# A change to a kernel

A Trainium2 kernel in raw Bass. Each change is traced through the code before it is run; then its result is given, and at the end why.

## The inputs

The reference program's inputs, by name, type and shape:

~~~text
x: float32 [8, 256, 256]
ctx_1024: float32 [8, 256, 256]
L0_attn_weight_q: float32 [256, 256]
L0_attn_weight_k: float32 [256, 256]
L0_attn_weight_v: float32 [256, 256]
L0_attn_theta: float32 [256]
L0_xattn_wq: float32 [256, 256]
L0_xattn_bq: float32 [256]
L0_xattn_wk: float32 [256, 256]
L0_xattn_bk: float32 [256]
L0_xattn_wv: float32 [256, 256]
L0_xattn_bv: float32 [256]
L0_xattn_wo: float32 [256, 256]
L0_xattn_bo: float32 [256]
L0_ffn_gate_w: float32 [16, 256]
L0_ffn_w1: float32 [16, 256, 1024]
L0_ffn_w2: float32 [16, 1024, 256]
~~~

## The kernel

This version passes the check below. Parts that the changes do not touch are left out, as marked.

~~~python
from contextlib import ExitStack
import concourse.bass as bass
from concourse import mybir
ALU = mybir.AluOpType
ACT = mybir.ActivationFunctionType
AX = mybir.AxisListType.X
F32 = mybir.dt.float32
BF16 = mybir.dt.bfloat16
F32R = mybir.dt.float32r
U32 = mybir.dt.uint32
P = 128
B, S, D = 8, 256, 256
KD = D // P
TOK = B * S
NT = TOK // P
PAIRS = B // 2
PT = 2 * S
TPP = PT // P
H, DH = 16, 16
HG = P // DH
G = H // HG
STACKED = 16 * 2 * G * 6
U = 4
NU = H // U
PARTS = 3
PASSES = ((0, 0), (1, 0), (0, 1))
COMBOS = ((0, 0), (0, 1), (1, 0), (1, 1), (0, 2), (2, 0))
KS = len(COMBOS) * DH
KM = KS + 2
VW = 32
E, F = 16, 1024
FT = F // P
CAP = int(1.25 * TOK / E)
HALF = CAP // 2
SLOTS = E * CAP
REC = D + 4
FAR = float(1 << 20)
EPS = 1e-5
NEG = -1e30
WR = 4
C_ID, C_DECAY, C_MASK, C_BEFORE, C_IOTA, C_TOK = 0, 128, 384, 512, 640, 656
C_END = C_TOK + NT
def decoder_layer(nc, x, ctx_in, wq1, wk1, wv1, theta, wq, bq, wk, bk, wv, bv, wo, bo,
                  gate_w, w1, w2, consts, out):
    slots = nc.dram_tensor("slots", (SLOTS, REC), F32, kind="Internal").ap()
    x_v = x.rearrange("b s d -> (b s) d").rearrange("(t p) d -> p t d", p=P)
    ctx_v = ctx_in.rearrange("b s d -> (b s) d").rearrange("(t p) d -> p t d", p=P)
    out_rows = out.rearrange("b s d -> (b s) d")
    with ExitStack() as stack:
        def sb(name, shape, dt=F32):
            return stack.enter_context(nc.sbuf_tensor(name, shape, dt))
        def sem(name):
            return stack.enter_context(nc.semaphore(name))
        bank = [stack.enter_context(nc.psum_tensor(f"bank{i}", [P, 512], F32))[:] for i in range(8)]
        pair = bank[5].rearrange("p (q c) -> p q c", q=2)
        half_bank = (bank[5], bank[1])
        SCORE_BANK = (bank[0], bank[1], bank[6])
# ... lines 58 to 64 left out
        ones_b = sb("ones_b", [P, P], BF16)
# ... lines 66 to 77 left out
        turn = sb("turn", [P, KD])
# ... lines 79 to 95 left out
            def again(word):
                at[0] = word
# ... lines 98 to 118 left out
        va = cut([2, TPP, H, VW])
# ... lines 120 to 123 left out
        wqk1T = cut([2, KD, D])
# ... lines 125 to 128 left out
        xs = sb("xs", [P, NT, D])
# ... lines 130 to 142 left out
        with ExitStack() as early:
            def pair_of_parts(name, width):
                return tuple(early.enter_context(nc.sbuf_tensor(f"{name}_{part}", [P, KD, width], F32R))[:]
                             for part in ("high", "low"))
# ... lines 147 to 169 left out
        def late_rows(b):
            return xn2[:, b % 2, 0:2, :]
        def late_place(b):
            return xn2[:, b % 2, 2:4, 0:CAP]
        cst_in, wa_in, wb_in, sm_in = sem("cst_in"), sem("wa_in"), sem("wb_in"), sem("sm_in")
        x_in = [sem(f"x_in{p}") for p in range(PAIRS)]
# ... lines 176 to 184 left out
        id_in, wv_in, th_in = sem("id_in"), sem("wv_in"), sem("th_in")
        blank_ok, half_ok, ones_ok, cast_ok, turn_ok = (sem("blank_ok"), sem("half_ok"), sem("ones_ok"),
                                                        sem("cast_ok"), sem("turn_ok"))
        wT_pe, wT_ok, gram_pe, gram_ok = sem("wT_pe"), sem("wT_ok"), sem("gram_pe"), sem("gram_ok")
        dve_c, pool_c, act_c = sem("dve_c"), sem("pool_c"), sem("act_c")
        stat1, rstd1, xn1_ok = sem("stat1"), sem("rstd1"), sem("xn1_ok")
        stat2, rstd2, xn2_ok = sem("stat2"), sem("rstd2"), sem("xn2_ok")
        t1_pe, whole1_ok, high1_ok, low1_ok = sem("t1_pe"), sem("whole1_ok"), sem("high1_ok"), sem("low1_ok")
        gram_low_ok, wv1_high_ok, wv1_low_ok = sem("gram_low_ok"), sem("wv1_high_ok"), sem("wv1_low_ok")
        u_pe, u_act, u_dve = sem("u_pe"), sem("u_act"), sem("u_dve")
# ... lines 195 to 197 left out
        rest_ok = sem("rest_ok")
        s_pe, s_max, m_pe, m_ok = sem("s_pe"), sem("s_max"), sem("m_pe"), sem("m_ok")
        st_pe, exp_ok, sel_ok, pv_pe, ot_ok = sem("st_pe"), sem("exp_ok"), sem("sel_ok"), sem("pv_pe"), sem("ot_ok")
        e1_pe, on_ok, e2_pe, oT2_ok, e3_pe, x3_ok = (sem("e1_pe"), sem("on_ok"), sem("e2_pe"), sem("oT2_ok"),
                                                     sem("e3_pe"), sem("x3_ok"))
        rstd3, rows3_ok, e4_pe, x3T_ok, e5_pe = sem("rstd3"), sem("rows3_ok"), sem("e4_pe"), sem("x3T_ok"), sem("e5_pe")
        iota_ok, late_ok, place_ok = sem("iota_ok"), sem("late_ok"), sem("place_ok")
        h2_pe, hT2_ok, h3_pe, hrow_ok = sem("h2_pe"), sem("hT2_ok"), sem("h3_pe"), sem("hrow_ok")
        h4_pe, hx3T_ok, h5_pe = sem("h4_pe"), sem("hx3T_ok"), sem("h5_pe")
        centred_ok, gwT_pe, gwT_ok, bias_ok = sem("centred_ok"), sem("gwT_pe"), sem("gwT_ok"), sem("bias_ok")
        seen_ok, kone_in, perm_ok = sem("seen_ok"), sem("kone_in"), sem("perm_ok")
        hot_ok, gexp_ok, e6_pe, slot_ok = sem("hot_ok"), sem("gexp_ok"), sem("e6_pe"), sem("slot_ok")
        xdn_ok, xdT_pe, xdT_ok = sem("xdn_ok"), sem("xdT_pe"), sem("xdT_ok")
        h_pe, h_act, h_dve, y_pe, yT_ok = sem("h_pe"), sem("h_act"), sem("h_dve"), sem("y_pe"), sem("yT_ok")
        z_pe, yo_ok = sem("z_pe"), sem("yo_ok")
        block = stack.enter_context(nc.Block())
        def piece_bank(p, i):
            return bank[7] if p else bank[2 + i % 2]
        def kt(w):
            return w.rearrange("(k p) n -> p k n", p=P)
        @block.sync
        def _(sp):
            sp.dma_start(xs[:, 0:TPP, :], x_v[:, 0:TPP, :]).then_inc(x_in[0], 16)
            sp.dma_start(wqk1[:, 1], kt(wk1)).then_inc(wa_in, 16)
            sp.dma_start(cst[:, C_DECAY:C_END], consts[:, C_DECAY:C_END]).then_inc(cst_in, 16)
            sp.dma_start(wv1_s[:], kt(wv1)).then_inc(wv_in, 16)
            sp.dma_start(gw_s[:], gate_w).then_inc(wv_in, 16)
            with nc.allow_non_contiguous_dma(reason="256 numbers, one a partition"):
                for i, w in ((1, bq), (2, bk)):
                    for g in range(G):
                        sp.dma_start(cols[:, i, g:g + 1], w[g * P:(g + 1) * P].rearrange("(h d) -> d h", h=HG)
                                     ).then_inc(sm_in, 16)
            for p in range(1, PAIRS):
                sp.dma_start(xs[:, TPP * p:TPP * (p + 1), :], x_v[:, TPP * p:TPP * (p + 1), :]).then_inc(x_in[p], 16)
            for w_s, w in ((wq_s, wq), (wk_s, wk), (wv_s, wv), (wo_s, wo)):
                sp.dma_start(w_s[:], kt(w)).then_inc(wb_in, 16)
            sp.dma_start(bv_s[:], bv.rearrange("(a n) -> a n", a=1).to_broadcast((P, D))).then_inc(wb_in, 16)
            sp.dma_start(bo_s[:], bo.rearrange("(a n) -> a n", a=1).to_broadcast((P, D))).then_inc(wb_in, 16)
            sp.dma_start(cx[:], ctx_v[:, 0:TPP, :]).then_inc(c_in[0], 16)
            sp.wait_ge(ones_ok, 1)
            for r in range(2):
                sp.dma_start(kst[KS + r:KS + r + 1].rearrange("r a h t -> r (a h t)"), ones_b[:]).then_inc(kone_in, 16)
            sp.wait_ge(blank_ok, 2)
            sp.dma_start(slots.rearrange("(p j) r -> p j r", p=P),
                         blank[:].rearrange("p (a r) -> p a r", a=1).to_broadcast((P, SLOTS // P, REC))
                         ).then_inc(blank_out, 16)
            def load_w(e):
                s = e % WR
                if e == 1:
                    sp.wait_ge(pv_pe, NU * B)
                elif e in (2, 3):
                    sp.wait_ge(st_pe, 3 * NU * B)
                elif e >= WR:
                    sp.wait_ge(h_pe, 3 * (e - WR + 1))
                sp.dma_start(w1_s[s], w1[e].rearrange("(k p) f -> p k f", p=P)).then_inc(w1_in[s], 16)
                if e >= WR:
                    sp.wait_ge(y_pe, e - WR + 1)
                sp.dma_start(w2_s[s], w2[e].rearrange("(j p) d -> p j d", p=P)).then_inc(w2_in[s], 16)
            def project(p, i):
                if i == 4 and p + 1 < PAIRS:
                    sp.wait_ge(pj_pe, 10 * p + 4)
                    sp.dma_start(cx[:], ctx_v[:, TPP * (p + 1):TPP * (p + 2), :]).then_inc(c_in[p + 1], 16)
# ... lines 260 to 273 left out
            def max_rows(b):
                sp.wait_ge(m_ok, b + 1)
                for r in range(2):
                    sp.dma_start(qst[KS + r:KS + r + 1, (b // 2) % 2, :, (b % 2) * S:(b % 2 + 1) * S], mrow[:, r, :]
                                 ).then_inc(max_in[b % 2], 16)
            def visit(b, v):
                if v == 3:
                    if b == B - 1:
                        load_w(1)
                    sp.wait_ge(x3_ok, b + 1)
                    sp.dma_start(out_rows[b * S:(b + 1) * S, :].rearrange("(q p) d -> p q d", p=P), rec[:, b % 2, :, 0:D]
                                 ).then_inc(row_out[b % 2], 16)
# ... lines 286 to 301 left out
            def load_x(e):
                if e >= 3:
                    sp.wait_ge(final_out[(e - 3) % 2], 32 * ((e - 3) // 2 + 1))
                sp.dma_start(xd[:, e % 3], slots[e * CAP:(e + 1) * CAP, :].rearrange("(j p) r -> p j r", p=HALF)
                             ).then_inc(xd_in[e % 3], 16)
# ... lines 307 to 318 left out
        def _(pool):
            chain = [0]
            def link(ins):
                chain[0] += 1
                ins.then_inc(pool_c, 1)
                pool.wait_ge(pool_c, chain[0])
            pool.memset(blank[:, 0:D + 3], 0.0).then_inc(blank_ok, 1)
            pool.memset(blank[:, D + 3:REC].bitcast(U32), int(FAR)).then_inc(blank_ok, 1)
            pool.memset(mhalf[:], -0.5).then_inc(half_ok, 1)
            pool.memset(ones_b[:], 1.0).then_inc(ones_ok, 1)
            pool.memset(seen[:, 0, :], 0.0).then_inc(ones_ok, 1)
            pool.wait_ge(half_ok, 1)
            def reciprocal_deviation(dst, var, n):
                link(pool.tensor_scalar(vare[:, 0:n], var, EPS, None, ALU.add))
                return pool.tensor_tensor(dst, vare[:, 0:n], mhalf[:, 0:n], ALU.pow)
            def norm1(p):
                pool.wait_ge(stat1, TPP * (p + 1))
                reciprocal_deviation(rstd[:, 0, TPP * p:TPP * (p + 1)], mv[:, 0, TPP * p:TPP * (p + 1), 1], TPP
                                     ).then_inc(rstd1, 1)
                pool.wait_ge(rstd1, p + 1)
            def norm2(p):
                pool.wait_ge(stat2, TPP * (p + 1))
                reciprocal_deviation(rstd[:, 1, TPP * p:TPP * (p + 1)], mv[:, 1, TPP * p:TPP * (p + 1), 1], TPP
                                     ).then_inc(rstd2, 1)
                pool.wait_ge(rstd2, p + 1)
            def bias_residual(p):
                for i in range(TPP):
                    bias_tile(p, i)
            def bias_tile(p, i):
                pool.wait_ge(xn2_ok, TPP * p + i + 1)
                pool.tensor_tensor(xs[:, TPP * p + i, :], xs[:, TPP * p + i, :], bo_s[:], ALU.add
                                       ).then_inc(xb_ok, 1)
            norm1(0)
            pool.wait_ge(cst_in, 16)
            pool.wait_ge(wv_in, 16 * 2)
            pool.wait_ge(wv1_high_ok, 1)
            pool.tensor_tensor(wv1_parts[1], wv1_s[:], wv1_parts[0].bitcast(F32), ALU.subtract).then_inc(wv1_low_ok, 1)
            va_heads = va.rearrange("p a t h w -> p (a t h) w")
            pool.memset(va_heads[:, :, DH + 1:VW], 0.0).then_inc(ones_ok, 1)
            pool.memset(va_heads[:, :, DH:DH + 1], 1.0).then_inc(ones_ok, 1)
            def retention(p):
                for k in range(KD):
                    pool.wait_ge(low1_ok, 2 * p + k + 1)
                    pool.tensor_tensor(xT[:, k, :], xT_parts[0][:, k, :].bitcast(F32),
                                       xT_parts[1][:, k, :].bitcast(F32), ALU.add).then_inc(whole1_ok, 1)
                if p + 1 < PAIRS:
                    norm1(p + 1)
                if p >= 1:
                    norm2(p - 1)
                if p == 0:
                    pool.wait_ge(wb_in, 16 * 6)
                    for w_to, w_of in ((wq_p, wq_s), (wk_p, wk_s)):
                        for k in range(KD):
                            for g in range(G):
                                pool.tensor_copy(w_to[:, k, g], w_of[:, k, g * P:(g + 1) * P].rearrange(
                                    "p (h d) -> p d h", h=HG)).then_inc(perm_ok, 1)
                if 1 <= p <= 2:
                    bias_residual(p - 1)
            def rest(p, n):
                which, g = n // 2, n % 2
                pool.wait_ge(pj_act, 8 * p + 5 + n)
                pool.tensor_tensor(qk[:, g, :], qk[:, g, :], parts[:, which, g, 0, :], ALU.subtract
                                   ).then_inc(rest_ok, 1)
            def select(b, u, j):
                n = 3 * (NU * b + u) + j
                pool.wait_ge(exp_ok, n + 1)
                heads = U if j == 0 else 2
                view = pT[:, n % 6, :].rearrange("p (h q) -> p h q", h=heads)[:, :, 0:P]
                pool.affine_select(out=view, in_=view, compare_op=ALU.is_ge, fill=0.0, base=0,
                                   pattern=[[0, heads], [1, P]], channel_multiplier=-1).then_inc(sel_ok, 1)
            def norm3(b):
                pool.wait_ge(x3_ok, b + 1)
                link(pool.tensor_scalar(var3[:], rec[:, b % 2, :, D + 1:D + 2], EPS, None, ALU.add))
                pool.tensor_tensor(rec[:, b % 2, :, D + 1:D + 2], var3[:],
                                   mhalf[:, 0:2].rearrange("p (q a) -> p q a", a=1), ALU.pow).then_inc(rstd3, 1)
                if b >= LATE:
                    pool.wait_ge(rstd3, b + 1)
                    pool.wait_ge(pj_pe, 10 * (PAIRS - 2 + b % 2) + 2)
                    for q in range(2):
                        pool.tensor_scalar(late_rows(b)[:, q, :], rec[:, b % 2, q, 0:D], rec[:, b % 2, q, D:D + 1],
                                           rec[:, b % 2, q, D + 1:D + 2], ALU.subtract, ALU.mult).then_inc(late_ok, 1)
            def scatter(b):
                pool.wait_ge(slot_ok, b + 1)
                if b == 0:
                    pool.wait_ge(blank_out, 16)
                if b == LATE:
                    pool.wait_ge(xd_in[0], 16)
                for q in range(2):
                    t = 2 * b + q
                    pool.indirect_dma_start(
                        out=slots, out_offset=bass.IndirectOffsetOnAxis(ap=slot_u[:, t:t + 1], axis=0),
                        in_=rec[:, b % 2, q, :], in_offset=None, bounds_check=SLOTS - 1, oob_is_err=False
                    ).then_inc(scattered[b % 2], 16)
# ... lines 412 to 436 left out
            for e in range(E):
                pool.wait_ge(yo_ok, e + 1)
                for j in range(2):
                    pool.indirect_dma_start(
                        out=out_rows, out_offset=bass.IndirectOffsetOnAxis(
                            ap=xd[:, e % 3, j, D + 3:REC].bitcast(U32), axis=0),
                        in_=yo[:, e % 2, j, :], in_offset=None, bounds_check=TOK - 1, oob_is_err=False
                    ).then_inc(final_out[e % 2], 16)
            pool.wait_ge(final_out[0], 32 * (E // 2))
            pool.wait_ge(final_out[1], 32 * (E // 2))
        @block.scalar
        def _(act):
            chain = [0]
            def link(ins):
                chain[0] += 1
                ins.then_inc(act_c, 1)
                act.wait_ge(act_c, chain[0])
            def copy(dst, src):
                return act.activation(dst, src, ACT.Copy)
            act.dma_start(cst[:, 0:P], consts[:, 0:P]).then_inc(id_in, 16)
            act.dma_start(wqk1[:, 0], kt(wq1)).then_inc(wa_in, 16)
            with nc.allow_non_contiguous_dma(reason="256 numbers, one a partition"):
                act.dma_start(cols[:, 0, :], theta.rearrange("(k p) -> p k", p=P)).then_inc(th_in, 16)
            act.wait_ge(th_in, 16)
            act.activation(turn[:], cols[:, 0, :], ACT.Exp, scale=0.0).then_inc(turn_ok, 1)
            act.wait_ge(wv_in, 16 * 2)
            copy(wv1_parts[0], wv1_s[:]).then_inc(wv1_high_ok, 1)
            def retention(p):
                act.wait_ge(t1_pe, 2 * p + 1)
                copy(xT_parts[0][:, 0, :], bank[0]).then_inc(high1_ok, 1)
                act.wait_ge(t1_pe, 2 * p + 2)
                copy(xT_parts[0][:, 1, :], bank[1]).then_inc(high1_ok, 1)
                if p == 0:
                    for g in range(KD):
                        act.wait_ge(gram_pe, g + 1)
                        copy(gram_parts[0][:, g, :], bank[4 + g][:, 0:D]).then_inc(gram_ok, 1)
                act.wait_ge(u_pe, 2 * p + 1)
                copy(uT[:, 0, :], bank[0]).then_inc(u_act, 1)
                act.wait_ge(v_pe, 2 * p + 1)
                copy(v1[:, 0:2, :].rearrange("p t d -> p (t d)"), bank[4]).then_inc(v_act, 1)
            def project(p, i):
                if i >= 8:
                    return
                act.wait_ge(pj_pe, 10 * p + i + 1)
                if i < 4:
                    dst = (xT, cT)[i // 2][:, i % 2, :]
                    copy(dst, piece_bank(p, i)).then_inc(pj_act, 1)
                else:
                    which, g = (i - 4) // 2, i % 2
                    n = (2 * p + which) * G + g
                    if n >= G:
                        act.wait_ge(split_ok, n - G + 1)
                    if p >= 1:
                        act.wait_ge(stack_in[p - 1], STACKED)
                    if p == 0 and i == 4:
                        act.wait_ge(sm_in, 16 * 2 * G)
                    link(act.activation(qk[:, g, :], piece_bank(p, i), ACT.Identity,
                                        bias=cols[:, 1 + which, g:g + 1]))
                    act.activation(parts[:, which, g, 0, :], piece_bank(p, i), ACT.Identity,
                                   bias=cols[:, 1 + which, g:g + 1]).then_inc(pj_act, 1)
            def exps(b, u, j):
                n = 3 * (NU * b + u) + j
                act.wait_ge(st_pe, n + 1)
                if n >= 6:
                    act.wait_ge(pv_pe, (n - 6) // 3 + 1)
                act.activation(pT[:, n % 6, :], bank[2 + n % 2], ACT.Exp, scale=1.0 / D ** 0.5).then_inc(exp_ok, 1)
            def heads_out(b, u):
                n = NU * b + u
                act.wait_ge(pv_pe, n + 1)
                if b >= 2:
                    act.wait_ge(e1_pe, 2 * (b - 1))
                copy(oT[:, b % 2, u, :], bank[4][:, 0:S]).then_inc(ot_ok, 1)
            def visit(b, v):
                if v == 1:
                    act.wait_ge(e2_pe, b + 1)
                    copy(oT2[:].rearrange("p q k t -> p q (k t)"), pair[:, :, 0:D]).then_inc(oT2_ok, 1)
                if v == 3:
                    act.wait_ge(e4_pe, b + 1)
                    copy(x3T[:].rearrange("p q k t -> p q (k t)"), pair[:, :, 0:D]).then_inc(x3T_ok, 1)
                if v == 4:
                    act.wait_ge(bias_ok, b + 1)
# ... lines 518 to 543 left out
            for q in range(2):
                act.wait_ge(h2_pe, q + 1)
                copy(oT2[:, q].rearrange("p k t -> p (k t)"), half_bank[q][:, 0:D]).then_inc(hT2_ok, 1)
            for q in range(2):
                act.wait_ge(h4_pe, q + 1)
                copy(x3T[:, q].rearrange("p k t -> p (k t)"), half_bank[q][:, 0:D]).then_inc(hx3T_ok, 1)
            visit(B - 1, 4)
            def turned(e):
                act.wait_ge(xdT_pe, e + 1)
                copy(xdT.rearrange("p k c -> p (k c)"), bank[0][:, 0:KD * CAP]).then_inc(xdT_ok, 1)
            turned(0)
            for e in range(E):
                for i in (0, 2):
                    act.wait_ge(h_pe, 3 * e + i + 1)
                    n = 3 if i == 0 else 2
                    act.activation(hT[:, 3 * i:3 * i + n, :].rearrange("p f c -> p (f c)"),
                                   bank[1 + i][:, 0:n * CAP], ACT.Relu).then_inc(h_act, 1)
                if e + 1 < E:
                    turned(e + 1)
                act.wait_ge(y_pe, e + 1)
                copy(yT.rearrange("p k c -> p (k c)"), bank[4][:, 0:KD * CAP]).then_inc(yT_ok, 1)
        @block.vector
        def _(dve):
            chain = [0]
            def link(ins):
                chain[0] += 1
                ins.then_inc(dve_c, 1)
                dve.wait_ge(dve_c, chain[0])
            def stats1(p):
                dve.wait_ge(x_in[p], 16)
                for i in range(TPP):
                    dve.bn_stats(stats[:, i, :], xs[:, TPP * p + i, :]).then_inc(dve_c, 1)
                chain[0] += TPP
                dve.wait_ge(dve_c, chain[0])
                for i in range(TPP):
                    dve.bn_aggr(mv[:, 0, TPP * p + i, :], stats[:, i, :]).then_inc(stat1, 1)
                dve.wait_ge(stat1, TPP * (p + 1))
            def apply1(p):
                dve.wait_ge(rstd1, p + 1)
                for i in range(TPP):
                    t = TPP * p + i
                    last = dve.tensor_scalar(xn1[:, i, :], xs[:, t, :], mv[:, 0, t, 0:1], rstd[:, 0, t:t + 1],
                                             ALU.subtract, ALU.mult)
                last.then_inc(xn1_ok, 1)
            def stats2(p):
                for i in range(TPP):
                    dve.bn_stats(stats[:, i, :], xs[:, TPP * p + i, :]).then_inc(dve_c, 1)
                chain[0] += TPP
                dve.wait_ge(dve_c, chain[0])
                for i in range(TPP):
                    dve.bn_aggr(mv[:, 1, TPP * p + i, :], stats[:, i, :]).then_inc(stat2, 1)
                dve.wait_ge(stat2, TPP * (p + 1))
            def apply2(p, i):
                dve.wait_ge(rstd2, p + 1)
                if p >= 2:
                    dve.wait_ge(pj_pe, 10 * (p - 2) + 2)
                t = TPP * p + i
                dve.tensor_scalar(xn2[:, p % 2, i, :], xs[:, t, :], mv[:, 1, t, 0:1], rstd[:, 1, t:t + 1],
                                  ALU.subtract, ALU.mult).then_inc(xn2_ok, 1)
            stats1(0)
            dve.wait_ge(cst_in, 16)
            dve.wait_ge(id_in, 16)
            dve.tensor_copy(ident_b[:], ident).then_inc(cast_ok, 1)
            dve.tensor_copy(before_b[:], cst[:, C_BEFORE:C_BEFORE + P]).then_inc(cast_ok, 1)
            for i in range(4):
                dve.tensor_copy(mask_b[:, i * P:(i + 1) * P], cst[:, C_MASK:C_MASK + P]).then_inc(cast_ok, 1)
            apply1(0)
            dve.wait_ge(turn_ok, 1)
            for i in range(4):
                dve.wait_ge(wT_pe, i + 1)
                dve.tensor_scalar(wqk1T[:, i // 2, i % 2, :], bank[4 + i][:, 0:D], turn[:, i % 2:i % 2 + 1], None,
                                  ALU.mult).then_inc(wT_ok, 1)
            def residual1(p):
                for i in range(TPP):
                    dve.wait_ge(o1_pe, TPP * p + 2 * (i // 2) + 2)
                    t = TPP * p + i
                    dve.tensor_tensor(xs[:, t, :], xs[:, t, :], bank[2 + i // 2][:, (i % 2) * D:(i % 2 + 1) * D],
                                      ALU.add).then_inc(x1_ok, 1)
                dve.wait_ge(x1_ok, TPP * (p + 1))
            def decayed(p):
                for i in range(2):
                    dve.wait_ge(s1_pe, 2 * p + i + 1)
                    dve.tensor_tensor(pr[:, i, 0:2 * P], bank[6 + i][:, 0:2 * P], decay, ALU.mult).then_inc(pr_ok, 1)
                    dve.tensor_tensor(pr[:, i, 2 * P:3 * P], bank[6 + i][:, 2 * P:3 * P], decay[:, 0:P],
                                      ALU.mult).then_inc(pr_ok, 1)
            def centre_gates():
                dve.wait_ge(wv_in, 16 * 2)
                link(dve.bn_stats(gw_st[:], gw_s[:]))
                link(dve.bn_aggr(gw_mv[:], gw_st[:]))
                dve.tensor_scalar(gw_c[:], gw_s[:], gw_mv[:, 0:1], None, ALU.subtract).then_inc(centred_ok, 1)
            def retention(p):
                for k in range(KD):
                    dve.wait_ge(high1_ok, 2 * p + k + 1)
                    dve.tensor_tensor(xT_parts[1][:, k, :], bank[k], xT_parts[0][:, k, :].bitcast(F32),
                                      ALU.subtract).then_inc(low1_ok, 1)
                if p == 0:
                    for g in range(KD):
                        dve.wait_ge(gram_ok, g + 1)
                        dve.tensor_tensor(gram_parts[1][:, g, :], bank[4 + g][:, 0:D], gram_parts[0][:, g, :].bitcast(F32),
                                          ALU.subtract).then_inc(gram_low_ok, 1)
                if p >= 1:
                    residual1(p - 1)
                if p + 1 < PAIRS:
                    stats1(p + 1)
                dve.wait_ge(u_pe, 2 * p + 2)
                dve.tensor_copy(uT[:, 1, :], bank[1]).then_inc(u_dve, 1)
                if p + 1 < PAIRS:
                    apply1(p + 1)
                if p >= 1:
                    stats2(p - 1)
                if p == 0:
                    centre_gates()
                dve.wait_ge(v_pe, 2 * p + 2)
                dve.tensor_copy(v1[:, 2:4, :].rearrange("p t d -> p (t d)"), bank[5]).then_inc(v_dve, 1)
                decayed(p)
                if p == 0:
                    dve.wait_ge(gwT_pe, 1)
                    dve.tensor_copy(gwT[:].rearrange("p k e -> p (k e)"), bank[2][:, 0:KD * E]).then_inc(gwT_ok, 1)
                if 1 <= p <= 2:
                    for i in range(TPP):
                        apply2(p - 1, i)
            def split(p, n):
                which, g = n // 2, n % 2
                dve.wait_ge(rest_ok, 2 * G * p + n + 1)
                link(dve.tensor_copy(parts[:, which, g, 1, :], qk[:, g, :]))
                dve.tensor_tensor(parts[:, which, g, 2, :], qk[:, g, :], parts[:, which, g, 1, :], ALU.subtract
                                  ).then_inc(split_ok, 1)
            def project(p, i):
                if i >= 8:
                    dve.wait_ge(pj_pe, 10 * p + i + 1)
                    if i == 8:
                        dve.wait_ge(ones_ok, 4)
                        if p >= 2:
                            dve.wait_ge(pv_pe, NU * 2 * (p - 1))
                    for j in range(2):
                        dve.tensor_tensor(
                            va[:, p % 2, 2 * (i - 8) + j, :, 0:DH],
                            piece_bank(p, i)[:, j * D:(j + 1) * D].rearrange("p (h w) -> p h w", h=H),
                            bv_s[:].rearrange("p (h w) -> p h w", h=H), ALU.add).then_inc(pj_dve, 1)
            def maxima(b, u, j):
                n = 3 * (NU * b + u) + j
                dve.wait_ge(s_pe, n + 1)
                if u == 0 and j == 0 and b >= 2:
                    dve.wait_ge(m_pe, b - 1)
                if j == 0:
                    dve.tensor_reduce(mx[:, b % 2, 0, U * u:U * u + U],
                                      SCORE_BANK[n % 3].rearrange("p (h k) -> p h k", h=U), AX, ALU.max).then_inc(s_max, 1)
                else:
                    h = U * u + 2 * (j - 1)
                    dve.tensor_reduce(mx[:, b % 2, 1, h:h + 2],
                                      SCORE_BANK[n % 3].rearrange("p (h k) -> p h k", h=2), AX, ALU.max).then_inc(s_max, 1)
            def maxima_rows(b):
                dve.wait_ge(m_pe, b + 1)
                if b >= 1:
                    dve.wait_ge(max_in[(b - 1) % 2], 32 * ((b - 1) // 2 + 1))
                link(dve.tensor_scalar(mrow[:, 0, :], bank[7][0:H, 0:S], -1.0, None, ALU.mult))
                dve.scalar_tensor_tensor(out=mrow[:, 1, :], in0=bank[7][0:H, 0:S], scalar=-1.0, in1=mrow[:, 0, :],
                                         op0=ALU.mult, op1=ALU.subtract).then_inc(m_ok, 1)
            def normalise(e):
                dve.wait_ge(xd_in[e % 3], 16 * (e // 3 + (2 if e % 3 == 0 and e else 1)))
                if e >= 1:
                    dve.wait_ge(xdT_pe, e)
                for j in range(2):
                    last = dve.tensor_scalar(xdn[:, j, :], xd[:, e % 3, j, 0:D], xd[:, e % 3, j, D:D + 1],
                                             xd[:, e % 3, j, D + 1:D + 2], ALU.subtract, ALU.mult)
                last.then_inc(xdn_ok, 1)
            def visit(b, v):
                r = b % 2
                if v in (0, SECOND):
# ... lines 713 to 716 left out
                    dve.tensor_tensor(o_n[:, q, :].rearrange("p (h w) -> p h w", w=DH), heads[:, :, 0:DH],
                                      rden[:, q, :].rearrange("p (h a) -> p h a", a=1).to_broadcast((P, H, DH)),
                                      ALU.mult).then_inc(on_ok, 1)
                if v == 2:
                    dve.wait_ge(e3_pe, b + 1)
# ... lines 722 to 734 left out
                if v == 4:
# ... lines 736 to 755 left out
                    dve.scalar_tensor_tensor(out=gsm[:, 1, :], in0=top[:, :, 0], scalar=-1.0,
                                             in1=rec[:, r, :, D + 1], op0=ALU.mult, op1=ALU.mult).then_inc(bias_ok, 1)
                    dve.tensor_copy(rec[:, r, :, D + 3:REC].bitcast(U32),
                                    cst[:, C_TOK + 2 * b:C_TOK + 2 * b + 2].rearrange("p (q a) -> p q a", a=1))
                if v == 5:
# ... lines 761 to 781 left out
                    if b + 1 < B:
                        if b == 0:
                            dve.wait_ge(ones_ok, 2)
                        link(dve.tensor_tensor(ahead[:, 0, :], hot[:, 0, :], hot[:, 1, :], ALU.add))
                        dve.tensor_tensor(seen[:, (b + 1) % 2, :], seen[:, b % 2, :], ahead[:, 0, :], ALU.add
# ... lines 787 to 833 left out
            def finish(e):
                dve.wait_ge(z_pe, e + 1)
                if e == 0:
                    dve.wait_ge(xd_in[0], 32)
                if e >= 2:
                    dve.wait_ge(final_out[e % 2], 32 * (e // 2))
                for j in range(2):
                    last = dve.scalar_tensor_tensor(
                        out=yo[:, e % 2, j, :], in0=bank[5][0:HALF, j * D:(j + 1) * D],
                        scalar=xd[:, e % 3, j, D + 2:D + 3], in1=xd[:, e % 3, j, 0:D], op0=ALU.mult, op1=ALU.add)
                last.then_inc(yo_ok, 1)
# ... lines 845 to 856 left out
        def _(pe):
            def stay_warm(products):
                for _ in range(products):
                    pe.matmul(bank[7][:, 0:P], ones_b[:], ones_b[:], start=True, stop=True)
            pe.wait_ge(ones_ok, 1)
            stay_warm(WARM_START)
            pe.wait_ge(id_in, 16)
            pe.wait_ge(wa_in, 16 * 2)
            for i in range(4):
                w, kc = i // 2, i % 2
                for r in range(KD):
                    last = pe.transpose(bank[4 + i][:, r * P:(r + 1) * P], wqk1[:, w, r, kc * P:(kc + 1) * P], ident)
                last.then_inc(wT_pe, 1)
            def turn_gates():
                pe.wait_ge(centred_ok, 1)
                for k in range(KD):
                    last = pe.transpose(bank[2][:, k * E:(k + 1) * E], gw_c[:, k * P:(k + 1) * P], ident[0:E, 0:E])
                last.then_inc(gwT_pe, 1)
            def turn_rows(p):
                pe.wait_ge(xn1_ok, p + 1)
                for k in range(KD):
                    for i in range(TPP):
                        last = pe.transpose(bank[k][:, i * P:(i + 1) * P], xn1[:, i, k * P:(k + 1) * P], ident)
                    last.then_inc(t1_pe, 1)
            def fold_weights():
                pe.wait_ge(wT_ok, 4)
                for m in range(KD):
                    for k in range(KD):
                        last = pe.matmul(bank[4 + m][:, 0:D], wqk1T[:, 0, k, m * P:(m + 1) * P], wqk1T[:, 1, k, :],
                                         start=(k == 0), stop=(k == KD - 1))
                    last.then_inc(gram_pe, 1)
            def fold(p):
                pe.wait_ge(low1_ok, 2 * (p + 1))
                if p == 0:
                    pe.wait_ge(gram_low_ok, KD)
                for m in range(KD):
                    for k in range(KD):
                        for a, b in PASSES:
                            last = pe.matmul(bank[m], gram_parts[a][:, k, m * P:(m + 1) * P], xT_parts[b][:, k, :],
                                             start=(k == 0 and a == b), stop=(k == KD - 1 and b == 1))
                    last.then_inc(u_pe, 1)
            def values1(p):
                if p == 0:
                    pe.wait_ge(wv1_low_ok, 1)
                for i in range(TPP):
                    for k in range(KD):
                        for a, b in PASSES:
                            last = pe.matmul(bank[4 + i // 2][:, (i % 2) * D:(i % 2 + 1) * D],
                                             xT_parts[a][:, k, i * P:(i + 1) * P], wv1_parts[b][:, k, :],
                                             start=(k == 0 and a == b), stop=(k == KD - 1 and b == 1),
                                             skip_group_check=True)
                    if i % 2:
                        last.then_inc(v_pe, 1)
# ... lines 910 to 922 left out
            def retain(p):
                if p >= 1:
                    pe.wait_ge(x1_ok, TPP * p)
                else:
                    pe.wait_ge(gwT_ok, 1)
                if p == FIRST_PROJECTED:
                    pe.wait_ge(pj_dve, 4)
                pe.wait_ge(pr_ok, 4 * (p + 1))
                pe.wait_ge(v_act, p + 1)
                pe.wait_ge(v_dve, p + 1)
                for i in range(TPP):
                    b, q = i // 2, i % 2
                    dst = bank[2 + i // 2][:, q * D:(q + 1) * D]
                    last = pe.matmul(dst, pr[:, b, q * P:(q + 1) * P], v1[:, 2 * b, :], start=True, stop=(q == 0))
                    if q == 1:
                        last = pe.matmul(dst, pr[:, b, 2 * P:3 * P], v1[:, 2 * b + 1, :], start=False, stop=True)
                    last.then_inc(o1_pe, 1)
            turned = [0]
            def pieces_read(p, i):
                p, i = (p, i) if i else (p - 1, 10)
                if i <= 8:
                    pe.wait_ge(pj_act, 8 * p + i)
                else:
                    pe.wait_ge(pj_dve, 4 * p + 2 * (i - 8))
# ... lines 947 to 1000 left out
            def maxima_turned(b, T):
                pe.wait_ge(s_max, 3 * NU * (b + 1))
                pieces_read(*next_piece(T))
                if b >= 1:
                    pe.wait_ge(m_ok, b)
                for q in range(2):
                    last = pe.transpose(bank[7][0:H, q * P:(q + 1) * P], mx[:, b % 2, q, :], ident)
                last.then_inc(m_pe, 1)
                turned[0] = b + 1
# ... lines 1010 to 1047 left out
            def early_slots():
                pe.wait_ge(xdn_ok, 1)
                pe.wait_ge(s_max, 3 * NU * B)
                for k in range(KD):
                    for j in range(2):
                        pe.matmul(bank[0][:, k * CAP + j * HALF:k * CAP + (j + 1) * HALF], xdn[:, j, k * P:(k + 1) * P],
                                  ident[0:HALF, 0:HALF], start=(k == 0 and j == 0), stop=False, skip_group_check=True)
            def late_slots(b):
                pe.wait_ge(late_ok, 2 * (b - LATE + 1))
                pe.wait_ge(place_ok, 2 * (b - LATE + 1))
                for k in range(KD):
                    for q in range(2):
                        last = pe.matmul(bank[0][:, k * CAP:(k + 1) * CAP], late_rows(b)[:, q, k * P:(k + 1) * P],
                                         late_place(b)[:, q, :], start=False, stop=(b == B - 1 and q == 1),
                                         skip_group_check=True)
                if b == B - 1:
                    last.then_inc(xdT_pe, 1)
            def turn_slots(e):
                pe.wait_ge(xdn_ok, e + 1)
                for k in range(KD):
                    for j in range(2):
                        last = pe.transpose(bank[0][:, k * CAP + j * HALF:k * CAP + (j + 1) * HALF],
                                            xdn[:, j, k * P:(k + 1) * P], ident[0:HALF, 0:HALF])
                last.then_inc(xdT_pe, 1)
# ... lines 1072 to 1121 left out
            def last_closing():
# ... lines 1123 to 1151 left out
                for q in range(2):
# ... lines 1153 to 1156 left out
                    last.then_inc(h5_pe, 1)
                stay_warm(WARM_LAST[3])
                pe.wait_ge(hot_ok, b + 1)
                pe.wait_ge(seen_ok, b)
                for q in range(2):
                    dst = half_bank[q][:, 32:32 + E]
                    pe.matmul(dst, before_b[:], hot[:, q, :], start=True, stop=False)
                    if q == 1:
                        pe.matmul(dst, ones_b[:], hot[:, 0, :], start=False, stop=False)
                    last = pe.matmul(dst, ones_b[:], seen[:, r, :], start=False, stop=True)
                last.then_inc(e6_pe, 1)
                stay_warm(WARM_LAST[4])
                late_slots(b)
                stay_warm(WARM_LAST[5])
            for p in range(PAIRS):
                turn_rows(p)
                if p == 0:
                    fold_weights()
                else:
                    retain(p - 1)
                fold(p)
                values1(p)
                scores1(p)
                if p == 0:
                    turn_gates()
                if p == FIRST_PROJECTED:
                    pe.wait_ge(perm_ok, 2 * KD * G)
                    pe.wait_ge(x1_ok, TPP * FIRST_PROJECTED)
                    for i in range(10):
                        project(0, i)
            pe.wait_ge(cast_ok, 6)
            pe.wait_ge(ones_ok, 4)
            for T in range(EARLY):
                scores(0, T // 3, T % 3)
            retain(PAIRS - 1)
            for T in STEPS:
                if scored_at(T) and T >= EARLY:
                    b, k = scored_at(T)
                    scores(b, k // 3, k % 3)
                if B * BANKS < T < (B + 1) * BANKS + LEAD + PE_VISITS[0]:
                    pe.wait_ge(m_ok, B)
                    stay_warm(WARM_TAIL)
                if weighed_at(T):
                    b, k = weighed_at(T)
# ... lines 1201 to 1210 left out
            def hidden(e):
                pe.wait_ge(xdT_ok, e + 1)
                pe.wait_ge(w1_in[e % WR], 16 * (e // WR + 1))
                for f in range(FT):
                    for k in range(KD):
                        last = pe.matmul(bank[1 + f // 3][:, (f % 3) * CAP:(f % 3 + 1) * CAP],
                                         w1_s[e % WR][:, k, f * P:(f + 1) * P], xdT[:, k, :],
                                         start=(k == 0), stop=(k == KD - 1), skip_group_check=True)
                    if f % 3 == 2 or f == FT - 1:
                        last.then_inc(h_pe, 1)
            def back(e):
                pe.wait_ge(yT_ok, e + 1)
                if e >= 1:
                    pe.wait_ge(yo_ok, e)
                for j in range(2):
                    for k in range(KD):
                        last = pe.transpose(bank[5][0:HALF, j * D + k * P:j * D + (k + 1) * P],
                                            yT[:, k, j * HALF:(j + 1) * HALF], ident)
                last.then_inc(z_pe, 1)
            def outward(e):
                pe.wait_ge(w2_in[e % WR], 16 * (e // WR + 1))
                for k in range(KD):
                    for f in range(FT):
                        if k == 0 and f in (0, 6):
                            pe.wait_ge(h_act, 2 * e + 1 + (f == 6))
                        if k == 0 and f == 3:
                            pe.wait_ge(h_dve, e + 1)
                        last = pe.matmul(bank[4][:, k * CAP:(k + 1) * CAP], w2_s[e % WR][:, f, k * P:(k + 1) * P],
                                         hT[:, f, :], start=(f == 0), stop=(f == FT - 1), skip_group_check=True)
                last.then_inc(y_pe, 1)
# ... lines 1241 to 1251 left out
BANKS = 3 * NU
LAST = BANKS - 1
LEAD = 3
FIRST_PROJECTED = PAIRS - 2
NORM, SECOND = 6, 7
PE_VISITS = {0: 4, SECOND: 5, 1: 6, 2: 8, 3: 10, 4: 12, 5: 14}
DVE_VISITS = {0: 4, SECOND: 5, 2: 8, 4: 12, 5: 14}
ACT_VISITS = {1: 6, 3: 10, 4: 13}
POOL_VISITS = {NORM: 9, 5: 17}
POOL_LAST = {NORM: 9, 5: 15}
LATE = B - 2
SP_VISITS = {3: 11}
PIECES = (0, 2, 4, 6, 8, 10, 13, 15, 18, 20)
SPLITS = (10, 13, 15, 17)
STACKS = (13, 14, 15, 17)
NEXT_ROWS = (12, 13, 14, 15)
EARLY, STATS_AT, IOTA_AT = 2, 7, 3
WARM_START = 60
WARM_TAIL = 5
WARM_LAST = (8, 8, 4, 15, 18, 10)
STEPS = range((B + 1) * BANKS + LEAD + max(POOL_VISITS.values()) + 1)
def scored_at(T):
    return divmod(T, BANKS) if T < B * BANKS else None
def weighed_at(T):
    t = T - BANKS - LEAD
    return divmod(t, BANKS) if 0 <= t < B * BANKS else None
def sums_at(T):
    t = T - BANKS - LEAD
    return t // 3 - 1 if t % 3 == 2 and 3 <= t < B * BANKS + 3 else None
def visits_at(T, visits, last=None):
    return [(b, v) for b in range(B) for v, late in (last if last and b >= B - 2 else visits).items()
            if T == (b + 2) * BANKS + LEAD + late]
def piece_at(T):
    p, r = divmod(T + 2 * BANKS, 2 * BANKS)
    return (p, PIECES.index(r)) if 1 <= p < PAIRS and r in PIECES else None
def split_at(T, steps=SPLITS):
    p, r = divmod(T + 2 * BANKS, 2 * BANKS)
    return (p, steps.index(r)) if 1 <= p < PAIRS and r in steps else None
def rows_at(T):
    p, r = divmod(T, 2 * BANKS)
    return (p + 2, NEXT_ROWS.index(r)) if 0 <= p < PAIRS - 2 and r in NEXT_ROWS else None
def next_piece(T):
    later = [piece_at(t) for t in range(T + 1, T + 1 + 2 * BANKS) if piece_at(t)]
    return later[0] if later else (PAIRS, 0)
def turned_at(T):
    t = T
    return t // BANKS if t % BANKS == LAST and 0 <= t < B * BANKS else None
_INS = ['x', 'ctx_1024', 'L0_attn_weight_q', 'L0_attn_weight_k', 'L0_attn_weight_v', 'L0_attn_theta',
        'L0_xattn_wq', 'L0_xattn_bq', 'L0_xattn_wk', 'L0_xattn_bk', 'L0_xattn_wv', 'L0_xattn_bv',
        'L0_xattn_wo', 'L0_xattn_bo', 'L0_ffn_gate_w', 'L0_ffn_w1', 'L0_ffn_w2']
def constants():
    import numpy as np
    r, c = np.arange(P)[:, None], np.arange(P)[None, :]
    q = np.arange(2 * P)[None, :]
    decay = np.where(q >= r, np.float32(0.96875) ** np.maximum(q - r, 0).astype(np.float32), 0)
    return np.concatenate([
        np.eye(P), decay, np.where(c > r, NEG, 0), (r < c), np.broadcast_to(np.arange(E)[None, :], (P, E)),
        r + P * np.arange(NT)[None, :]], axis=1).astype(np.float32)
def kernel(**inputs):
# ... lines 1311 to 1316 left out
    for name, a in [(n, inputs[n]) for n in _INS] + [("constants", constants())]:
        a = _np.ascontiguousarray(a)
        arrays[f"in_{name}_dram"] = a
        args.append(nc.dram_tensor(f"in_{name}_dram", a.shape, _mybir.dt.from_np(a.dtype), kind="ExternalInput").ap())
    out = nc.dram_tensor("out_0_dram", (B, S, D), _mybir.dt.float32, kind="ExternalOutput").ap()
# ... lines 1322 to 1325 left out
~~~

## The check

Each version is built for the chip and then run in the instruction-level simulator with its race detector on. The run must end, and the outputs must be finite and agree with the reference within bounds. A version can fail by a data race, a semaphore race, a deadlock, NaN or inf, wrong values, a read of memory that it has not written, or a refusal by the build. The simulator fills memory that was never written with NaN and refuses most reads of bytes that still belong to an earlier tile. The race detector takes semaphore waits and drains, with what follows from them, as order. Queue order serves between TensorE's matmuls and transposes, except in the row-tile case below; on another engine it does not order a compute instruction's write after an earlier compute instruction's read, whatever the distance. It also counts as data races, when nothing orders them, two engines on one PSUM bank and 32-partition quadrant, reads included; two matmuls from different row tiles of one tiling mode into one bank and quadrant; and two Pool instructions in which different Q7 cores both read or both write the same 16 partitions, the cores being counted from each operand's start partition. A wait on an engine's compute instruction covers its earlier compute instructions. Most reads of SBUF or PSUM bytes last written under another tensor's name are refused, padding included.

## Change 1, to the kernel above

~~~diff
--- before.py
+++ after.py
@@ -204,6 +204,7 @@
         iota_ok, late_ok, place_ok = sem("iota_ok"), sem("late_ok"), sem("place_ok")
         h2_pe, hT2_ok, h3_pe, hrow_ok = sem("h2_pe"), sem("hT2_ok"), sem("h3_pe"), sem("hrow_ok")
         h4_pe, hx3T_ok, h5_pe = sem("h4_pe"), sem("hx3T_ok"), sem("h5_pe")
+        x_half = sem("x_half")
         centred_ok, gwT_pe, gwT_ok, bias_ok = sem("centred_ok"), sem("gwT_pe"), sem("gwT_ok"), sem("bias_ok")
         seen_ok, kone_in, perm_ok = sem("seen_ok"), sem("kone_in"), sem("perm_ok")
         hot_ok, gexp_ok, e6_pe, slot_ok = sem("hot_ok"), sem("gexp_ok"), sem("e6_pe"), sem("slot_ok")
@@ -217,7 +218,8 @@
             return w.rearrange("(k p) n -> p k n", p=P)
         @block.sync
         def _(sp):
-            sp.dma_start(xs[:, 0:TPP, :], x_v[:, 0:TPP, :]).then_inc(x_in[0], 16)
+            sp.dma_start(xs[:, 0:2, :], x_v[:, 0:2, :]).then_inc(x_half, 16)
+            sp.dma_start(xs[:, 2:TPP, :], x_v[:, 2:TPP, :]).then_inc(x_in[0], 16)
             sp.dma_start(wqk1[:, 1], kt(wk1)).then_inc(wa_in, 16)
             sp.dma_start(cst[:, C_DECAY:C_END], consts[:, C_DECAY:C_END]).then_inc(cst_in, 16)
             sp.dma_start(wv1_s[:], kt(wv1)).then_inc(wv_in, 16)
@@ -327,6 +329,9 @@
             pool.memset(mhalf[:], -0.5).then_inc(half_ok, 1)
             pool.memset(ones_b[:], 1.0).then_inc(ones_ok, 1)
             pool.memset(seen[:, 0, :], 0.0).then_inc(ones_ok, 1)
+            va_heads = va.rearrange("p a t h w -> p (a t h) w")
+            pool.memset(va_heads[:, :, DH + 1:VW], 0.0).then_inc(ones_ok, 1)
+            pool.memset(va_heads[:, :, DH:DH + 1], 1.0).then_inc(ones_ok, 1)
             pool.wait_ge(half_ok, 1)
             def reciprocal_deviation(dst, var, n):
                 link(pool.tensor_scalar(vare[:, 0:n], var, EPS, None, ALU.add))
@@ -352,10 +357,8 @@
             pool.wait_ge(cst_in, 16)
             pool.wait_ge(wv_in, 16 * 2)
             pool.wait_ge(wv1_high_ok, 1)
+            pool.wait_ge(xn1_ok, 1)
             pool.tensor_tensor(wv1_parts[1], wv1_s[:], wv1_parts[0].bitcast(F32), ALU.subtract).then_inc(wv1_low_ok, 1)
-            va_heads = va.rearrange("p a t h w -> p (a t h) w")
-            pool.memset(va_heads[:, :, DH + 1:VW], 0.0).then_inc(ones_ok, 1)
-            pool.memset(va_heads[:, :, DH:DH + 1], 1.0).then_inc(ones_ok, 1)
             def retention(p):
                 for k in range(KD):
                     pool.wait_ge(low1_ok, 2 * p + k + 1)
@@ -459,17 +462,22 @@
                 act.dma_start(cols[:, 0, :], theta.rearrange("(k p) -> p k", p=P)).then_inc(th_in, 16)
             act.wait_ge(th_in, 16)
             act.activation(turn[:], cols[:, 0, :], ACT.Exp, scale=0.0).then_inc(turn_ok, 1)
+            act.wait_ge(turn_ok, 1)
+            for i in range(4):
+                act.wait_ge(wT_pe, i + 1)
+                act.activation(wqk1T[:, i // 2, i % 2, :], bank[4 + i][:, 0:D], ACT.Identity,
+                               scale=turn[:, i % 2:i % 2 + 1]).then_inc(wT_ok, 1)
             act.wait_ge(wv_in, 16 * 2)
             copy(wv1_parts[0], wv1_s[:]).then_inc(wv1_high_ok, 1)
             def retention(p):
+                if p == 0:
+                    for g in range(KD):
+                        act.wait_ge(gram_pe, g + 1)
+                        copy(gram_parts[0][:, g, :], bank[4 + g][:, 0:D]).then_inc(gram_ok, 1)
                 act.wait_ge(t1_pe, 2 * p + 1)
                 copy(xT_parts[0][:, 0, :], bank[0]).then_inc(high1_ok, 1)
                 act.wait_ge(t1_pe, 2 * p + 2)
                 copy(xT_parts[0][:, 1, :], bank[1]).then_inc(high1_ok, 1)
-                if p == 0:
-                    for g in range(KD):
-                        act.wait_ge(gram_pe, g + 1)
-                        copy(gram_parts[0][:, g, :], bank[4 + g][:, 0:D]).then_inc(gram_ok, 1)
                 act.wait_ge(u_pe, 2 * p + 1)
                 copy(uT[:, 0, :], bank[0]).then_inc(u_act, 1)
                 act.wait_ge(v_pe, 2 * p + 1)
@@ -570,8 +578,10 @@
                 ins.then_inc(dve_c, 1)
                 dve.wait_ge(dve_c, chain[0])
             def stats1(p):
-                dve.wait_ge(x_in[p], 16)
+                dve.wait_ge(x_half if p == 0 else x_in[p], 16)
                 for i in range(TPP):
+                    if p == 0 and i == 2:
+                        dve.wait_ge(x_in[0], 16)
                     dve.bn_stats(stats[:, i, :], xs[:, TPP * p + i, :]).then_inc(dve_c, 1)
                 chain[0] += TPP
                 dve.wait_ge(dve_c, chain[0])
@@ -608,11 +618,6 @@
             for i in range(4):
                 dve.tensor_copy(mask_b[:, i * P:(i + 1) * P], cst[:, C_MASK:C_MASK + P]).then_inc(cast_ok, 1)
             apply1(0)
-            dve.wait_ge(turn_ok, 1)
-            for i in range(4):
-                dve.wait_ge(wT_pe, i + 1)
-                dve.tensor_scalar(wqk1T[:, i // 2, i % 2, :], bank[4 + i][:, 0:D], turn[:, i % 2:i % 2 + 1], None,
-                                  ALU.mult).then_inc(wT_ok, 1)
             def residual1(p):
                 for i in range(TPP):
                     dve.wait_ge(o1_pe, TPP * p + 2 * (i // 2) + 2)
@@ -632,15 +637,15 @@
                 link(dve.bn_aggr(gw_mv[:], gw_st[:]))
                 dve.tensor_scalar(gw_c[:], gw_s[:], gw_mv[:, 0:1], None, ALU.subtract).then_inc(centred_ok, 1)
             def retention(p):
-                for k in range(KD):
-                    dve.wait_ge(high1_ok, 2 * p + k + 1)
-                    dve.tensor_tensor(xT_parts[1][:, k, :], bank[k], xT_parts[0][:, k, :].bitcast(F32),
-                                      ALU.subtract).then_inc(low1_ok, 1)
                 if p == 0:
                     for g in range(KD):
                         dve.wait_ge(gram_ok, g + 1)
                         dve.tensor_tensor(gram_parts[1][:, g, :], bank[4 + g][:, 0:D], gram_parts[0][:, g, :].bitcast(F32),
                                           ALU.subtract).then_inc(gram_low_ok, 1)
+                for k in range(KD):
+                    dve.wait_ge(high1_ok, 2 * p + k + 1)
+                    dve.tensor_tensor(xT_parts[1][:, k, :], bank[k], xT_parts[0][:, k, :].bitcast(F32),
+                                      ALU.subtract).then_inc(low1_ok, 1)
                 if p >= 1:
                     residual1(p - 1)
                 if p + 1 < PAIRS:
@@ -1169,10 +1174,11 @@
                 late_slots(b)
                 stay_warm(WARM_LAST[5])
             for p in range(PAIRS):
+                if p == 0:
+                    stay_warm(WARM_WEIGHTS)
+                    fold_weights()
                 turn_rows(p)
-                if p == 0:
-                    fold_weights()
-                else:
+                if p >= 1:
                     retain(p - 1)
                 fold(p)
                 values1(p)
@@ -1267,6 +1273,7 @@
 NEXT_ROWS = (12, 13, 14, 15)
 EARLY, STATS_AT, IOTA_AT = 2, 7, 3
 WARM_START = 60
+WARM_WEIGHTS = 24
 WARM_TAIL = 5
 WARM_LAST = (8, 8, 4, 15, 18, 10)
 STEPS = range((B + 1) * BANKS + LEAD + max(POOL_VISITS.values()) + 1)
~~~

### Trace

1. The diff, hunk by hunk.
 - Hunk 1: new semaphore `x_half`.
 - Hunk 2 (sync): the `xs[:, 0:TPP, :]` load becomes two, tiles 0 to 1 on `x_half` and tiles 2 to 3 on `x_in[0]`.
 - Hunk 3 (pool): the two `va` memsets, each incrementing `ones_ok`, move up behind the `seen` memset.
 - Hunk 4 (pool): they leave their old place; a wait `xn1_ok >= 1` precedes the `wv1_parts[1]` subtraction.
 - Hunk 5 (scalar): the four scalings of `wqk1T` from `bank[4 + i]` arrive as Identity activations with `scale=turn[...]`; the gram copies in `retention(0)` move ahead of the `xT_parts` copies.
 - Hunk 6 (vector): `stats1(0)` waits on `x_half`, then on `x_in[0]` at i == 2.
 - Hunk 7 (vector): the four scalings go, with the waits `turn_ok >= 1` and `wT_pe >= 1..4`.
 - Hunk 8 (vector): the gram low parts move ahead of the `xT_parts` low parts.
 - Hunk 9 (tensor): at p == 0, `stay_warm(WARM_WEIGHTS)` and `fold_weights()` now run before `turn_rows(0)`.
 - Hunk 10: `WARM_WEIGHTS = 24`.

2. `x_half`. One DMA increments it by 16, and the one wait is for 16. The Trainium skill's DMA page says that only the full 16 means the data has landed, and advises one semaphore per transfer in flight; the two loads follow that. `stats1(0)` reads tiles 0 and 1 after `x_half`, and tiles 2 and 3 after `x_in[0]`. `apply1(0)` comes later on the same queue, behind both waits. The increments of `dve_c` still number 4. No printed reader of `xs` uses `x_in[0]` alone. This change holds.

3. The `va` memsets. Increments of `ones_ok` now run: `ones_b` 1, `seen` 2, zeros 3, ones 4, all from Pool and in the same sequence as before. The waits are for 1 (sync, tensor), 2 and 4 (vector) and 4 (tensor), so each value means the same memset as before. Could an earlier write to `va` land on bytes still live under another cut? The arena's layout is in left-out lines (`cut`, `again`), so that cannot be settled here. The two memsets write disjoint columns, 17:32 and 16, so they do not conflict with each other.

4. Pool's new wait. Does `xn1_ok >= 1` close a cycle? It comes from `apply1(0)`, which needs `rstd1 >= 1` from `norm1(0)`, earlier on Pool, and DVE's casts need only `cst_in` and `id_in`. Nothing there needs `wv1_low_ok`, so no cycle forms.

5. The scalar scalings. `turn` is written by the same engine, and `act.wait_ge(turn_ok, 1)` orders its read. Operands: a PSUM fp32 input `[P, 256]`, an SBUF `[P, 1]` scale, and an SBUF output. ScalarE may read PSUM, and ACTIVATE accepts a per-partition pointer as scale. `wT_pe` comes from tensor transposes that wait on `ones_ok`, `id_in` and `wa_in >= 32`, none of which depends on a later scalar instruction. So the loop's trips i = 0, 1, 2, 3 read `bank[4]`, `bank[5]`, `bank[6]`, `bank[7]` after `wT_pe` 1, 2, 3, 4. Who else touches those banks before `wT_ok` reaches 4?

6. The tensor queue in order: `stay_warm(WARM_START)` writes `bank[7][:, 0:P]`; then the transposes for i = 0..3 fill `bank[4 + i][:, r * P:(r + 1) * P]`, so i = 3 puts `wqk1[:, 1, r, 128:256]` transposed into `bank[7][:, 0:256]` and raises `wT_pe` to 4. The definitions follow, then the loop's first trip, p == 0: `stay_warm(WARM_WEIGHTS)`. Its body is 24 times `pe.matmul(bank[7][:, 0:P], ones_b[:], ones_b[:], start=True, stop=True)`, with no wait. Only after that does `fold_weights()` execute `pe.wait_ge(wT_ok, 4)`.

7. Does any earlier wait on the tensor queue cover the read of `bank[7]`? Between the transposes and the 24 products none is printed: the waits on `ones_ok`, `id_in` and `wa_in` all stand before the transposes. The first signal that ACT has read the bank is the fourth `wT_ok`, and it is awaited after the products. From the other side, ACT's `wT_pe >= 4` orders its read after the transposes, and not after or before the products, which increment nothing. So the ACT read of `bank[7][:, 0:256]` and the PE writes of `bank[7][:, 0:128]` are unordered: the same bytes, and the same bank in all four quadrants. The Trainium skill's PSUM page names a TensorE write and a ScalarE read of one bank and quadrant as a `PSUM_COLLISION`, without arbitration by the chip.

8. Could the old order have hidden this? Formerly no warm-up products stood there: `turn_rows(0)`, which writes banks 0 and 1 only, came first, then the wait on `wT_ok`. The 24 products are new, and they are the only PE access to `bank[7]` in that window.

9. The values, if the products came first: each writes a sum of 128 ones, so columns 0 to 127 of `bank[7]` become 128.0 in place of the r = 0 half of wk1's transpose. `wqk1T[:, 1, 1, 0:128]` would be `turn` times 128, and the gram product built on it would be wrong. That is a second consequence of the same fault.

10. Remaining order in `retention(0)`. PE now does gram, then `turn_rows`; ACT copies grams, then `xT_parts`; DVE follows the same order. `gram_pe` 1 and 2 come before `t1_pe` 1 and 2, so the queues agree and no deadlock appears. `values1(0)` writes banks 4 and 5 behind `fold(0)`, which waits on `gram_low_ok >= 2`; DVE's gram reads wait on `gram_ok`, hence both readers of those banks are finished. `wT_ok >= 4` in `fold_weights` still protects banks 4 and 5 from the gram matmuls.

11. Weighing. One fault stands out: 24 unguarded writes to `bank[7]` against ACT's fourth scaling. The lack of order follows from the printed lines on every schedule, and the detector counts both the shared bytes and the shared bank. The wrong weights of step 9 would show only at the end-of-run comparison, after the race. The unseen arena layout could add a fault but is not needed. The forecast is a data race on PSUM bank 7.

Verdict before the run: it fails with a data race (chance of passing: 3 in 100).

### Result

The version failed with a data race.

~~~text
PsumBankConflict: PSUM bank conflict (core 0): Activation READ(bank7) and the earlier PE WRITE(bank7) both use PSUM bank 7, partitions 0-31, and nothing orders them: the earlier instruction is PE instruction #90 and engine Activation is only synchronized with PE instructions through #68.
Prior Instruction I-2904 :  PE Matmult out=[dt.float32@bank7_set:[[512, 128], [1, 128]]] in=[dt.bfloat16@ones_b_set:[[128, 128], [1, 128]], dt.bfloat16@ones_b_set:[[128, 128], [1, 128]]] start_tensor_calc=True stop_tensor_calc=True tile_size=(128, 128) tile_position=(0, 0) 
Current Instruction I-920 : ACT Activation wait:S[wT_pe]>=4 out=[dt.float32@region_w_set+1792:[[4096, 128], [1, 256]]] in=[dt.float32@bank7_set:[[512, 128], [1, 256]], 0, dt.float32@turn_set+1:[[2, 128], [1, 1]], 0] func=ActivationFunctionType.Identity  update:S[wT_ok]++1
~~~

## Trying a fix

Step 7 found it: I-920, at `wT_pe` 4, reads `bank7` and is ordered only through PE #68, the last transpose (60 + 8); #90 is one of `WARM_WEIGHTS`' 24 products. Either order or a free bank cures it; `bank[0]` keeps the products ahead of the `wT_ok` wait.

~~~diff
--- before.py
+++ after.py
@@ -861,7 +861,7 @@
         @block.tensor
         def _(pe):
-            def stay_warm(products):
+            def stay_warm(products, into=bank[7]):
                 for _ in range(products):
-                    pe.matmul(bank[7][:, 0:P], ones_b[:], ones_b[:], start=True, stop=True)
+                    pe.matmul(into[:, 0:P], ones_b[:], ones_b[:], start=True, stop=True)
             pe.wait_ge(ones_ok, 1)
             stay_warm(WARM_START)
@@ -1176,5 +1176,5 @@
             for p in range(PAIRS):
                 if p == 0:
-                    stay_warm(WARM_WEIGHTS)
+                    stay_warm(WARM_WEIGHTS, bank[0])
                     fold_weights()
                 turn_rows(p)
~~~

At p == 0 no printed line reads `bank[0]` before `t1_pe` 1. `turn_rows(0)` follows the products on the tensor queue and overwrites all 512 columns, so neither order nor values suffer. The other calls keep `bank[7]`, and no count changes. The remaining risk is a second fault hidden so far, chiefly the earlier `va` memsets in an arena whose layout is left out; the printed orders of the other moves hold, so a pass is likely. Chance of passing: 88 in 100.

The patched version passed the check.

The pass confirms that the products may keep their count and their place before the `wT_ok` wait once they write `bank[0]`; the patched version was not run on a chip. The patch cures the fault: it adds no wait, gives up no part of the change, and the unguarded write to the bank being read is gone. The moved `va` memsets passed with the rest, but no run tested that hunk alone.

## Why change 1 failed

The rule stands in the check, the message and the PSUM page: two engines on one bank and quadrant need an order between them. In the kernel before the change `turn_rows(0)`, on banks 0 and 1, and the `wT_ok` wait followed the transposes, so nothing rewrote the bank before that wait.

A run on a chip could go wrong (none was made): wrong read data where the accesses overlap, 128.0 in columns 0 to 127 where a product finishes before the read.

The trace in hindsight. The forecast was right, and by the real cause. Steps 6 and 7 decided it, and they hold. Step 9's "r = 0 half of wk1's transpose" is loose: `bank[7]` holds only the kc = 1 part, so a quarter of that transpose would be overwritten, as its `wqk1T[:, 1, 1, 0:128]` says. Step 3 left the arena layout behind `cut` open; the patched version, with the moved memsets, passed, which settles that doubt for the simulator.

To carry over. When matmuls, fillers included, are added between a producer and the wait that shows its PSUM result was read, check that they write no bank and quadrant that another engine has still to read, or put them behind that wait.
